# A change to a kernel

A Trainium2 kernel in raw Bass. Each change is traced through the code before it is run; then its result is given, and at the end why.

## The inputs

From the reference program:

~~~python
kernel_name = 'mk_decoder_preln_d2_seqx_r8_8c312d'
~~~

The reference program's inputs, by name, type and shape:

~~~text
x: float32 [4, 256, 256]
ctx_512: float32 [4, 256, 64]
L0_attn_W_Q: float32 [16, 256, 16]
L0_attn_W_K: float32 [16, 256, 16]
L0_attn_W_V: float32 [16, 256, 16]
L0_attn_W_G: float32 [256, 256]
L0_attn_W_O: float32 [256, 256]
L0_attn_gn_weight: float32 [256]
L0_attn_gn_bias: float32 [256]
L0_xattn_W_k: float32 [64, 64]
L0_xattn_b_k: float32 [64]
L0_xattn_ln_gamma: float32 [256]
L0_xattn_ln_beta: float32 [256]
L0_ffn_Wg: float32 [8, 256, 256]
L0_ffn_Wu: float32 [8, 256, 256]
L0_ffn_Wd: float32 [8, 256, 256]
L0_ffn_Wr: float32 [256, 8]
L0_ffn_temperature: float32 [1]
L1_attn_q_w: float32 [2048, 256]
L1_attn_q_b: float32 [2048]
L1_attn_k_w: float32 [2048, 256]
L1_attn_k_b: float32 [2048]
L1_attn_v_w: float32 [2048, 256]
L1_attn_v_b: float32 [2048]
L1_attn_a_w: float32 [16, 256]
L1_attn_a_b: float32 [16]
L1_attn_b_w: float32 [16, 256]
L1_attn_b_b: float32 [16]
L1_attn_og_w: float32 [2048, 256]
L1_attn_o_w: float32 [256, 2048]
L1_attn_o_b: float32 [256]
L1_ffn_gate_W_packed: int32 [2048, 128]
L1_ffn_gate_scales: float32 [2048, 8]
L1_ffn_up_W_packed: int32 [2048, 128]
L1_ffn_up_scales: float32 [2048, 8]
L1_ffn_down_W_packed: int32 [256, 1024]
L1_ffn_down_scales: float32 [256, 64]
~~~

## The kernel

This version passes the check below. Parts that the changes do not touch are left out, as marked.

~~~python
from contextlib import ExitStack
import numpy as np
import concourse.bass as bass
from concourse import mybir
ALU = mybir.AluOpType
ACT = mybir.ActivationFunctionType
AX = mybir.AxisListType
F32 = mybir.dt.float32
F32R = mybir.dt.float32r
BF16 = mybir.dt.bfloat16
I16 = mybir.dt.int16
I32 = mybir.dt.int32
P = 128
B, S, H = 4, 256, 256
T = B * S
# ... lines 16 to 22 left out
KVH, GRP, HD2 = 8, 4, 8
# ... lines 24 to 28 left out
def build_decoder(nc, ins, out):
    with ExitStack() as ctx:
# ... lines 31 to 37 left out
        PS = ctx.enter_context(nc.psum_tensor("PS", [P, 8, 512], F32))
# ... lines 39 to 139 left out
        def layer_norm(ph, parity=False, split=False):
# ... lines 141 to 146 left out
            with nc.Block() as block:
                @block.vector
                def _(dve):
# ... lines 150 to 165 left out
                    if split:
                        for j in range(NT // 2):
                            t = slice(j * 256, (j + 1) * 256)
# ... lines 169 to 219 left out
        with nc.Block() as block:
# ... lines 221 to 231 left out
            def _(pe):
                pe.wait_ge(a_wl, KT)
                def project(i):
                    tok = slice(i * 128, (i + 1) * 128)
                    for j, done in enumerate((a_qk, a_vg)):
# ... lines 237 to 241 left out
                        col = slice(j * 512, (j + 1) * 512)
# ... lines 243 to 265 left out
            def _(act):
                for i in range(NT + 1):
                    if i < NT:
                        r = lambda j: rot[:, i % 2, j * 256:(j + 1) * 256].rearrange("p (n o d) -> p n o d", o=1, d=HD0).to_broadcast([P, NH0, 2, HD0])
                        st = lambda stack: stack[:, i % 2, :].rearrange("p (n c d) -> p n c d", c=4, d=HD0)
                        for j, dst in enumerate((st(Qs)[:, :, 0:3:2, :], st(Ks)[:, :, 0:2, :])):
# ... lines 272 to 286 left out
            def _(dve):
                nc.vector.tensor_copy(identr, ident).then_inc(a_pad, 1)
                dve.wait_ge(ld_a, 16 * N_A)
                for i in range(NT + 1):
                    if i < NT:
# ... lines 292 to 300 left out
                        for j in range(2):
                            c = slice(j * 256, (j + 1) * 256)
# ... lines 303 to 309 left out
                    if i < NT:
                        for j, (stack, low) in enumerate(((Qs, 1), (Ks, 2))):
                            st = stack[:, i % 2, :].rearrange("p (n c d) -> p n c d", c=4, d=HD0)
                            dve.wait_ge(a_hi, 2 * i + j + 1)
                            nc.vector.tensor_tensor(st[:, :, low, :], rot[:, i % 2, j * 256:(j + 1) * 256].rearrange("p (n d) -> p n d", d=HD0),
                                                    st[:, :, 0, :].bitcast(F32), ALU.subtract).then_inc(a_low, 1)
# ... lines 316 to 323 left out
        with nc.Block() as block:
            n3 = lambda ap: ap.rearrange("p (n d) -> p n d", d=HD0)
            @block.gpsimd
            def _(pool):
                both = lambda ap: ap.rearrange("p (o f) -> p o f", o=1).to_broadcast([P, 2, 256])
                for b in range(B):
# ... lines 330 to 336 left out
            def _(pe):
                def scores(b, n):
                    g, r = n // 2, n % 4
                    row = slice(64 * (n % 2), 64 * (n % 2) + 48)
                    m = b * NH0 + n
                    if m >= 4:
                        pe.wait_ge(a_sev, m - 3)
                    nc.tensor.matmul(PS[:, r, 0:256], KTs[row, g, b * 256:b * 256 + 128], QT[row, g, b * 256:b * 256 + 256],
                                     start=True, stop=True)
                    nc.tensor.matmul(PS[:, r, 256:384], KTs[row, g, b * 256 + 128:b * 256 + 256],
                                     QT[row, g, b * 256 + 128:b * 256 + 256], start=True, stop=True).then_inc(a_s, 1)
                def mix(b, n):
                    m = b * NH0 + n
                    pe.wait_ge(a_sev, m + 1)
                    if n == 0 and b >= 2:
                        pe.wait_ge(a_yread, b - 1)
                    y = v3(PS[:, 4 + b % 2, :], 2, 256)
                    col = slice(16 * n, 16 * n + 16)
                    nc.tensor.matmul(y[:, 0, col], sT[:, n % 4, 0:128], v0[:, 2 * b, col], start=True, stop=True)
                    nc.tensor.matmul(y[:, 1, col], sT[:, n % 4, 128:256], v0[:, 2 * b, col], start=True, stop=False)
                    nc.tensor.matmul(y[:, 1, col], sT[:, n % 4, 256:384], v0[:, 2 * b + 1, col],
                                     start=False, stop=True).then_inc(a_pv, 1)
# ... lines 359 to 367 left out
                def project(b):
# ... lines 369 to 373 left out
                    for i in range(2):
                        t = slice(i * 128, (i + 1) * 128)
# ... lines 376 to 380 left out
                total = B * NH0
                for m in range(total + LAG):
                    if m < total:
                        scores(m // NH0, m % NH0)
                    if m >= LAG:
                        mix((m - LAG) // NH0, (m - LAG) % NH0)
# ... lines 387 to 390 left out
                turn(B - 1)
                project(B - 1)
            @block.scalar
            def _(act):
                for b in range(B):
# ... lines 396 to 402 left out
            def _(dve):
# ... lines 404 to 432 left out
                for m in range(B * NH0):
# ... lines 434 to 448 left out
                add(B - 2)
                means(B - 1)
                centre(B - 1)
                variances(B - 1)
                normed(B - 1)
                low(B - 1)
                add(B - 1)
                dve.wait_ge(a_xadd, B)
        layer_norm("B")
# ... lines 458 to 466 left out
            sem(f"b_{n}") for n in ("kv", "kvev", "o", "oev", "sim", "var", "sd", "norm", "max", "exp", "read"))
        with nc.Block() as block:
# ... lines 469 to 482 left out
            def _(pe):
# ... lines 484 to 490 left out
                for b in range(B):
# ... lines 492 to 502 left out
            def _(act):
# ... lines 504 to 506 left out
                for b in range(B):
# ... lines 508 to 577 left out
        with nc.Block() as block:
# ... lines 579 to 599 left out
            def _(pe):
                pe.wait_ge(c_wr, 1)
                for i in range(NT):
                    for k in range(KT):
                        tok = slice(i * 128, (i + 1) * 128)
# ... lines 605 to 607 left out
                def up(u):
                    e, c = cunits[u]
                    for m in range(KT):
# ... lines 611 to 615 left out
                        for j in range(2):
                            for k in range(KT):
                                cols, tok = slice(m * 128, (m + 1) * 128), slice(c * 512, (c + 1) * 512)
# ... lines 619 to 621 left out
                def down(u):
# ... lines 623 to 628 left out
                    for i in range(4):
                        for k in range(KT):
                            tok = slice(i * 128, (i + 1) * 128)
# ... lines 632 to 756 left out
        KS = at(2, "KS", 8192, F32R).rearrange("p (v t) -> p v t", v=KVH)
# ... lines 758 to 780 left out
        with nc.Block() as block:
# ... lines 782 to 784 left out
            def bank(s, turn):
                return PS[:, (9 * s + turn) % 4, :]
            @block.gpsimd
            def _(pool):
                nc.gpsimd.memset(KS.bitcast(F32), 1.0).then_inc(z_clear, 1)
# ... lines 790 to 809 left out
            def _(sp):
                for n in range(3, NH1):
# ... lines 812 to 814 left out
                    if n == 3:
                        sp.wait_ge(z_clear, 1)
                        sp.wait_ge(ctx_stored, 32)
                        for g in range(GRP):
                            for j, part in enumerate((0, 0, 1)):
                                r0 = 32 * g + HD2 * j
                                sp.dma_start(KS[r0:r0 + HD2, :, :].bitcast(F32), ctx_parts[part].rearrange("(v d) t -> d v t", d=HD2)).then_inc(ld_z, 16)
            @block.tensor
            def _(pe):
                pe.wait_ge(d_bw, 1)
                for i in range(NT):
                    for k in range(KT):
                        tok = slice(i * 128, (i + 1) * 128)
# ... lines 828 to 830 left out
                def tile(s, i):
                    n, c = dunits[s]
                    tok = slice((4 * c + i) * 128, (4 * c + i + 1) * 128)
                    out = bank(s, TILE[i])[:, 0:384]
# ... lines 835 to 838 left out
                def gate(s):
                    n, c = dunits[s]
                    tok = slice(c * 512, (c + 1) * 512)
                    for k in range(KT):
                        o = 768 + k * 128
                        last = mm3(bank(s, GATE), (dwh[:, n % 2, o:o + 128], dwl[:, n % 2, o:o + 128]),
                                   (hTh[:, k, tok], hTl[:, k, tok]), k == 0, k == 1)
                    last.then_inc(d_g, 1)
                def turned(s, turn, j, done):
                    for i in range(4):
                        last = nc.tensor.transpose(bank(s, turn)[:, i * 128:(i + 1) * 128],
                                                   tok_qkv[:, (s - 1) % 2, i, j * 128:(j + 1) * 128], ident)
                    last.then_inc(done, 1)
                def out_proj(u):
# ... lines 853 to 856 left out
                    for i in range(4):
                        t = slice(i * 128, (i + 1) * 128)
# ... lines 859 to 861 left out
                for s in range(ND + 2):
# ... lines 863 to 888 left out
                    if 1 <= s <= ND:
                        pe.wait_ge(d_kev, s)
                        pe.wait_ge(d_qev, s)
                        for i in range(4):
                            t = slice(i * 128, (i + 1) * 128)
                            last = nc.tensor.matmul(bank(s, SCORES)[:, t], kT1[:, (s - 1) % 2, t], qT1[:, (s - 1) % 2, t],
# ... lines 895 to 899 left out
                    if 1 <= s <= ND:
                        for i in range(4):
                            t = slice(i * 128, (i + 1) * 128)
                            pe.wait_ge(d_sev, 4 * (s - 1) + i + 1)
                            last = nc.tensor.matmul(bank(s, OUTS)[:, t], tok_qkv[:, (s - 1) % 2, i, 256:384], st1[:, (s - 1) % 2, t],
# ... lines 905 to 907 left out
            def _(act):
# ... lines 909 to 933 left out
                for s in range(ND + 2):
                    if s >= 2:
                        zhigh(s - 2)
                    if 1 <= s <= ND:
# ... lines 938 to 941 left out
                        nc.scalar.copy(kT1[:, (s - 1) % 2, :], bank(s, KEYS)).then_inc(d_kev, 1)
                    if s < ND and dunits[s][1] == 0 and 1 <= dunits[s][0] < NH1 - 1:
                        split(dunits[s][0] + 1)
                    if 1 <= s <= ND:
                        act.wait_ge(d_tq, s)
                        nc.scalar.copy(qT1[:, (s - 1) % 2, :], bank(s, QUERIES)).then_inc(d_qev, 1)
                    if s < ND:
# ... lines 949 to 951 left out
                        nc.scalar.activation(gate1[:, s % 2, :], bank(s, GATE), ACT.Silu).then_inc(d_gev, 1)
            @block.vector
            def _(dve):
# ... lines 955 to 969 left out
                def biased(u, i):
# ... lines 971 to 974 left out
                    nc.vector.tensor_tensor(tok_qkv[:, u % 2, i, :], bank(u, TILE[i])[:, 0:384], qkvb[:, n, :],
# ... lines 976 to 992 left out
                def masked(u):
# ... lines 994 to 997 left out
                    for i in range(4):
                        t = slice(i * 128, (i + 1) * 128)
                        nc.vector.scalar_tensor_tensor(st1[:, u % 2, t], bank(u + 1, SCORES)[:, t], scale_k[:, i:i + 1], mask_chunk[:, t],
                                                       ALU.mult, ALU.mult).then_inc(d_sev, 1)
                def gated(u):
# ... lines 1003 to 1006 left out
                    nc.vector.tensor_tensor(zf[:, u % 2, :], bank(u + 1, OUTS), gate1[:, u % 2, :], ALU.mult).then_inc(d_z1, 1)
# ... lines 1008 to 1032 left out
                dve.wait_ge(d_acc, ND)
                dve.wait_ge(d_x0, 1)
                for j in range(4):
                    nc.vector.tensor_tensor(x[:, 2 * j:2 * j + 2, :], x[:, 2 * j:2 * j + 2, :], v3(PS[:, 4 + j, :], 2, 256),
                                            ALU.add).then_inc(d_xadd, 1)
                dve.wait_ge(d_xadd, 4)
        f_codes = at(90, "f_codes", 6144, I32).rearrange("p (j w) -> p j w", j=8)
        f_scale = at(114, "f_scale", 6144).rearrange("p (j w) -> p j w", j=8)
        sel_raw = at(138, "sel_raw", 2048)
        sel = at(146, "sel", 2048, F32R).rearrange("p (j m) -> p j m", j=16)
        QT1 = at(34, "QT1", 2048, F32R).rearrange("p (v t) -> p v t", v=KVH)
        QT2 = at(42, "QT2", 2048, F32R).rearrange("p (v t) -> p v t", v=KVH)
        mT = at(50, "mT", 256, F32R)
        VS = at(52, "VS", 2048).rearrange("p (i v c) -> p i v c", i=NT, v=KVH)
        OS = v3(at(60, "OS", 512), 2, 256)
        mx = v3(at(62, "mx", 128), 2, 64)
        rden = v3(at(63, "rden", 64), 2, 32)
        on = at(64, "on", 512)
        PT = v4(at(66, "PT", 6144), 3, GRP, 512)
        SCALE2 = 1.0 / float(np.sqrt(HD2))
        e_ld, e_sel, e_vs = sem("e_ld"), sem("e_sel"), sem("e_vs")
        with nc.Block() as block:
            @block.sync
            def _(sp):
                sp.dma_start(sel_raw, ins["sel"]).then_inc(e_ld, 16)
                sp.dma_start(f_codes, ins["codes"]).then_inc(ld_f, 16)
                for blk in range(8):
                    sp.dma_start(f_scale[16 * blk:16 * blk + 16, :, :],
                                 ins["scales"][blk:blk + 1, :].to_broadcast([16, 6144]).rearrange("p (j w) -> p j w", j=8)).then_inc(ld_f, 16)
            @block.gpsimd
            def _(pool):
                nc.gpsimd.memset(VS, 0.0).then_inc(e_vs, 1)
                nc.gpsimd.memset(mT.bitcast(F32), 0.0).then_inc(e_vs, 1)
                pool.wait_ge(e_vs, 2)
                nc.gpsimd.memset(VS[:, :, :, HD2:HD2 + 1], 1.0).then_inc(e_vs, 1)
                nc.gpsimd.tensor_copy(VS[:, :, :, 0:HD2], ctx_s[:].rearrange("p i (v d) -> p i v d", d=HD2)).then_inc(e_vs, 1)
                pool.wait_ge(e_ld, 16)
                nc.gpsimd.tensor_copy(sel.rearrange("p j m -> p (j m)"), sel_raw).then_inc(e_sel, 1)
        layer_norm("E", split=True)
        e_t, e_tr, e_s, e_sr, e_nm, e_mt, e_pv, e_os, e_tp, e_on = (
            sem(f"e_{n}") for n in ("t", "tr", "s", "sr", "nm", "mt", "pv", "os", "tp", "on"))
        e_oread, e_x = sem("e_oread"), sem("e_x")
        with nc.Block() as block:
            NE = B * KVH
            turns_of = [4]
            for b in range(B):
                turns_of.append(turns_of[-1] + 1 + 4 + (4 if b + 1 < B else 0) + 4 * KVH)
            def turn_mt(b):
                return turns_of[b]
            def turn_q2(b, j):
                return turns_of[b] + 1 + j
            def turn_q1(b, j):
                return j if b == 0 else turns_of[b - 1] + 5 + j
            def turn_st(b, kv, g):
                return turns_of[b + 1] - 4 * KVH + 4 * kv + g
            def t_bank(k):
                return PS[:, 3 + k % 3, :]
            @block.tensor
            def _(pe):
                def take(k):
                    if k >= 3:
                        pe.wait_ge(e_tr, k - 2)
                    return t_bank(k)
                def stack1(b):
                    tok = slice(b * 256, (b + 1) * 256)
                    for j in range(4):
                        bank = take(turn_q1(b, j))
                        for kv in (2 * j, 2 * j + 1):
                            o = bank[:, (kv % 2) * 256:(kv % 2) * 256 + 256]
                            nc.tensor.matmul(o, sel[:, kv % 4, :], hTh[:, kv // 4, tok], start=True, stop=False)
                            last = nc.tensor.matmul(o, sel[:, 4 + kv % 4, :], hTl[:, kv // 4, tok], start=False, stop=True)
                        last.then_inc(e_t, 1)
                def stack2(b):
                    tok = slice(b * 256, (b + 1) * 256)
                    pe.wait_ge(e_tr, turn_mt(b) + 1)
                    for j in range(4):
                        bank = take(turn_q2(b, j))
                        for kv in (2 * j, 2 * j + 1):
                            o = bank[:, (kv % 2) * 256:(kv % 2) * 256 + 256]
                            nc.tensor.matmul(o, sel[:, kv % 4, :], hTh[:, kv // 4, tok], start=True, stop=False)
# ... lines 1113 to 1158 stand in the diff
                        pe.wait_ge(e_oread, m // 2)
                    for tt in range(2):
                        o = (m % 2) * 256 + tt * 128
                        last = nc.tensor.transpose(PS[:, 7, o:o + 128], OS[:, m % 2, tt * 128:(tt + 1) * 128], ident)
                    last.then_inc(e_tp, 1)
                pe.wait_ge(e_sel, 1)
                pe.wait_ge(e_vs, 4)
# ... lines 1166 to 1172 stand in the diff
                        mix(b * KVH - 2)
                        turn(b * KVH - 3)
                    stack2(b)
                    if b:
                        mix(b * KVH - 1)
                        turn(b * KVH - 2)
                    if b + 1 < B:
# ... lines 1180 to 1190 stand in the diff
                turn(NE - 3)
                mix(NE - 1)
                turn(NE - 2)
                turn(NE - 1)
            @block.scalar
            def _(act):
                def stacked(dst, k, j):
                    act.wait_ge(e_t, k + 1)
                    nc.scalar.copy(dst[:, 2 * j:2 * j + 2, :], v3(t_bank(k), 2, 256)).then_inc(e_tr, 1)
                def outputs(m):
                    act.wait_ge(e_pv, m + 1)
                    if m >= 2:
                        act.wait_ge(e_tp, m - 1)
                    nc.scalar.copy(OS[:, m % 2, :], PS[:, 6, 0:256]).then_inc(e_os, 1)
                for j in range(4):
                    stacked(QT1, turn_q1(0, j), j)
                for b in range(B):
                    act.wait_ge(e_t, turn_mt(b) + 1)
                    nc.scalar.activation(mT[0:32, :], t_bank(turn_mt(b))[0:32, 0:256], ACT.Copy, scale=-1.0).then_inc(e_tr, 1)
                    if b:
                        outputs(b * KVH - 3)
                        outputs(b * KVH - 2)
                    for j in range(4):
                        stacked(QT2, turn_q2(b, j), j)
                    if b:
                        outputs(b * KVH - 1)
                    if b + 1 < B:
                        for j in range(4):
                            stacked(QT1, turn_q1(b + 1, j), j)
                    for kv in range(KVH):
                        m = b * KVH + kv
                        if m >= 3:
                            act.wait_ge(e_pv, m - 2)
                        for g in range(GRP):
                            k = turn_st(b, kv, g)
                            act.wait_ge(e_t, k + 1)
                            nc.scalar.activation(PT[:, m % 3, g, :], t_bank(k), ACT.Exp, scale=SCALE2).then_inc(e_tr, 1)
                            if g == 1 and kv >= 3:
                                outputs(m - 3)
                outputs(NE - 3)
                outputs(NE - 2)
                outputs(NE - 1)
            @block.vector
            def _(dve):
                L = lambda inst: link(dve, "v", s_vec, inst)
                def maxima(b, kv):
                    for g in range(GRP):
                        k = (b * KVH + kv) * GRP + g
                        dve.wait_ge(e_s, k + 1)
                        if kv == 0 and g == 0 and b >= 2:
                            dve.wait_ge(e_t, turn_mt(b - 2) + 1)
                        h = mx[:, b % 2, :].rearrange("p (t h) -> p t h", t=2)[:, :, GRP * kv + g]
                        nc.vector.tensor_reduce(h, v3(PS[:, k % 3, :], 2, 256), AX.X, ALU.max).then_inc(e_sr, 1)
                def finish(j):
                    m = 2 * j
                    b, kv = m // KVH, m % KVH
                    dve.wait_ge(e_tp, m + 2)
                    o = PS[:, 7, :].rearrange("p (a t g c) -> p a t g c", a=2, t=2, g=GRP)
                    for a in range(2):
                        r = rden[:, a, 0:8].rearrange("p (t g o) -> p t g o", t=2, o=1)
                        L(nc.vector.reciprocal(r, o[:, a, :, :, HD2:HD2 + 1]))
                        n4 = on[:, a * 64:(a + 1) * 64].rearrange("p (t g d) -> p t g d", t=2, g=GRP)
                        inst = nc.vector.tensor_tensor(n4, o[:, a, :, :, 0:HD2], r.to_broadcast([P, 2, GRP, HD2]), ALU.mult)
                        if a == 1:
                            inst.then_inc(e_oread, 1)
                            dve.wait_ge(e_oread, j + 1)
                        else:
                            L(inst)
                    for a in range(2):
                        c0 = 32 * (kv + a)
                        xs = x[:, 2 * b:2 * b + 2, c0:c0 + 32]
                        nc.vector.tensor_tensor(xs, xs, v3(on[:, a * 64:(a + 1) * 64], 2, 32), ALU.add).then_inc(e_x, 1)
                    dve.wait_ge(e_x, 2 * j + 2)
                for kv in range(KVH):
                    maxima(0, kv)
                for b in range(B):
                    if b:
                        finish(b * KVH // 2 - 2)
                    for kv in range(KVH):
                        m = b * KVH + kv
                        if b + 1 < B:
                            maxima(b + 1, kv)
                        if kv == 4 or kv == 6 or (b and kv == 2):
                            finish((m - 4) // 2)
                finish(NE // 2 - 2)
                finish(NE // 2 - 1)
        layer_norm("F", parity=True, split=True)
        NW = 2 * 768
        code = at(0, "f_code", 768, I16)
        sign = at(3, "f_sign", 768, I16)
        lin = at(6, "f_lin", 768, BF16)
        val = v3(at(9, "f_val", 1536, BF16), 2, NW)
        wf = at(15, "f_wf", 1536)
        fwh = v3(at(21, "f_wh", 3072, F32R), 2, NW)
        fwl = v3(at(33, "f_wl", 3072, F32R), 2, NW)
        gel = v3(at(45, "f_gel", 1024), 2, 512)
        hf = v3(at(49, "f_hf", 1024), 2, 512)
        hh = v3(at(53, "f_hh", 1536, F32R), 3, 512)
        hl = v3(at(59, "f_hl", 1536, F32R), 3, 512)
        NSTEP = NB // 2
        f_val, f_wf, f_wh, f_wl = (sem(f"f_{n}") for n in ("val", "wf", "wh", "wl"))
        f_g, f_gel, f_hid, f_hh, f_hl, f_dn, f_add, f_out = (sem(f"f_{n}") for n in ("g", "gel", "hid", "hh", "hl", "dn", "add", "out"))
        with nc.Block() as block:
            funits = [(n, c) for n in range(NB) for c in range(2)]
            NF = len(funits)
            @block.gpsimd
            def _(pool):
                for j in range(NSTEP):
                    pool.wait_ge(f_val, j + 1)
                    if j >= 1:
                        pool.wait_ge(f_wh, j)
                        pool.wait_ge(f_wl, j)
                    nc.gpsimd.tensor_tensor(wf.rearrange("p (y w) -> p y w", y=2), val[:, j % 2, :].rearrange("p (y w) -> p y w", y=2),
                                            f_scale[:, j:j + 1, :].to_broadcast([P, 2, 768]), ALU.mult).then_inc(f_wf, 1)
                    pool.wait_ge(f_wh, j + 1)
                    nc.gpsimd.tensor_tensor(fwl[:, j % 2, :], wf, fwh[:, j % 2, :].bitcast(F32), ALU.subtract).then_inc(f_wl, 1)
            @block.tensor
            def _(pe):
                def w(part, n, which, k):
                    o = k * 768 + which * 256 + (n % 2) * 128
                    return part[:, (n // 2) % 2, o:o + 128]
                def up(u):
# ... lines 1313 to 1316 left out
                    tok = slice(c * 512, (c + 1) * 512)
# ... lines 1318 to 1322 left out
                def down(u):
# ... lines 1324 to 1326 left out
                    for i in range(4):
                        t = slice(i * 128, (i + 1) * 128)
# ... lines 1329 to 1362 left out
            def _(dve):
                L = lambda inst: link(dve, "v", s_vec, inst)
                dve.wait_ge(ld_f, 16 * 9)
                def dequant(j):
# ... lines 1367 to 1369 left out
                    for parity in range(2):
                        sl = slice(768 * parity, 768 * parity + 768)
# ... lines 1372 to 1411 left out
def shape_constants():
# ... lines 1413 to 1433 left out
    for q in range(4):
        for g in range(GRP):
            for d in range(HD2):
                row = 32 * q + HD2 * g + d
                sel[row, q, 32 * g + d] = sel[row, q, 32 * g + 16 + d] = 1.0
                sel[row, 4 + q, 32 * g + 8 + d] = 1.0
    for kv in range(KVH):
        for g in range(GRP):
            sel[GRP * kv + g, 8 + kv, 32 * g + 24] = 1.0
    return consts, tab.astype(np.float32), sel.reshape(P, 16 * P)
def kernel(**inputs):
# ... lines 1445 to 1448 left out
    heads = lambda w: w.transpose(1, 0, 2)
    even_odd = lambda w: [heads(w)[:, :, j::2].reshape(H, P) for j in range(2)]
# ... lines 1451 to 1456 left out
    arrays = {
        "x": a["x"].reshape(NT, P, H).transpose(1, 0, 2),
        "consts": consts, "rot_tab": rot_tab, "sel": sel,
        "wqkvg": kp(np.concatenate(even_odd(a["L0_attn_W_Q"]) + even_odd(a["L0_attn_W_K"])
                                   + [heads(a["L0_attn_W_V"]).reshape(H, 256), a["L0_attn_W_G"]], 1)),
# ... lines 1462 to 1485 left out
    return r.results[0]["out_x"].transpose(1, 0, 2).reshape(B, S, H)
~~~

## The check

Each version is built for the chip and then run in the instruction-level simulator with its race detector on. The run must end, and the outputs must be finite and agree with the reference within bounds. A version can fail by a data race, a semaphore race, a deadlock, NaN or inf, wrong values, a read of memory that it has not written, or a refusal by the build. The simulator fills memory that was never written with NaN and refuses most reads of bytes that still belong to an earlier tile. The race detector takes semaphore waits and drains, with what follows from them, as order. Queue order serves between TensorE's matmuls and transposes, except in the row-tile case below; on another engine it does not order a compute instruction's write after an earlier compute instruction's read, whatever the distance. It also counts as data races, when nothing orders them, two engines on one PSUM bank and 32-partition quadrant, reads included; two matmuls from different row tiles of one tiling mode into one bank and quadrant; and two Pool instructions in which different Q7 cores both read or both write the same 16 partitions, the cores being counted from each operand's start partition. A wait on an engine's compute instruction covers its earlier compute instructions. Most reads of SBUF or PSUM bytes last written under another tensor's name are refused, padding included.

## Change 1, to the kernel above

~~~diff
--- before.py
+++ after.py
@@ -1113,46 +1113,45 @@
                             nc.tensor.matmul(o, sel[:, 4 + kv % 4, :], hTl[:, kv // 4, tok], start=False, stop=False)
                             last = nc.tensor.matmul(o, sel[:, 8 + kv, :], mT, start=False, stop=True)
                         last.then_inc(e_t, 1)
-                def scores(b, kv):
-                    if kv == 0:
+                def scores(b, kv, g):
+                    if kv == 0 and g == 0:
                         pe.wait_ge(e_tr, turn_q1(b, 3) + 1)
-                    for g in range(GRP):
-                        k = (b * KVH + kv) * GRP + g
-                        if k >= 3:
-                            pe.wait_ge(e_sr, k - 2)
-                        row = slice(32 * g, 32 * g + 32)
-                        for tt in range(2):
-                            last = nc.tensor.matmul(PS[:, k % 3, tt * 256:(tt + 1) * 256], QT1[row, kv, tt * 128:(tt + 1) * 128],
-                                                    KS[row, kv, b * 256:(b + 1) * 256], start=True, stop=True)
-                        last.then_inc(e_s, 1)
+                    k = (b * KVH + kv) * GRP + g
+                    if k >= 3:
+                        pe.wait_ge(e_sr, k - 2)
+                    row = slice(32 * g, 32 * g + 32)
+                    for tt in range(2):
+                        last = nc.tensor.matmul(PS[:, k % 3, tt * 256:(tt + 1) * 256], QT1[row, kv, tt * 128:(tt + 1) * 128],
+                                                KS[row, kv, b * 256:(b + 1) * 256], start=True, stop=True)
+                    last.then_inc(e_s, 1)
                 def maxima(b):
                     pe.wait_ge(e_sr, (b + 1) * KVH * GRP)
                     bank = take(turn_mt(b))
                     for tt in range(2):
                         last = nc.tensor.transpose(bank[0:32, tt * 128:(tt + 1) * 128], mx[:, b % 2, tt * 32:(tt + 1) * 32], ident)
                     last.then_inc(e_t, 1)
-                def scores_t(b, kv):
-                    if kv == 0:
+                def scores_t(b, kv, g):
+                    if kv == 0 and g == 0:
                         pe.wait_ge(e_tr, turn_q2(b, 3) + 1)
-                    for g in range(GRP):
-                        bank = take(turn_st(b, kv, g))
-                        row = slice(32 * g, 32 * g + 32)
-                        for st in range(2):
-                            s0 = b * 256 + st * 128
-                            last = nc.tensor.matmul(bank[:, st * 256:(st + 1) * 256], KS[row, kv, s0:s0 + 128], QT2[row, kv, :],
-                                                    start=True, stop=True)
-                        last.then_inc(e_t, 1)
-                def mix(m):
+                    bank = take(turn_st(b, kv, g))
+                    row = slice(32 * g, 32 * g + 32)
+                    for st in range(2):
+                        s0 = b * 256 + st * 128
+                        last = nc.tensor.matmul(bank[:, st * 256:(st + 1) * 256], KS[row, kv, s0:s0 + 128], QT2[row, kv, :],
+                                                start=True, stop=True)
+                    last.then_inc(e_t, 1)
+                def mix(m, heads=range(GRP)):
                     b, kv = m // KVH, m % KVH
-                    pe.wait_ge(e_tr, turn_st(b, kv, 3) + 1)
-                    if m >= 1:
-                        pe.wait_ge(e_os, m)
-                    for g in range(GRP):
+                    for g in heads:
+                        pe.wait_ge(e_tr, turn_st(b, kv, g) + 1)
+                        if m >= 1 and g == 0:
+                            pe.wait_ge(e_os, m)
                         for st in range(2):
                             last = nc.tensor.matmul(PS[32 * g:32 * g + 32, 6, 0:256], VS[:, 2 * b + st, kv, :],
                                                     PT[:, m % 3, g, st * 256:(st + 1) * 256], start=st == 0, stop=st == 1,
                                                     tile_position=(0, 32 * g))
-                    last.then_inc(e_pv, 1)
+                        if g == GRP - 1:
+                            last.then_inc(e_pv, 1)
                 def turn(m):
                     pe.wait_ge(e_os, m + 1)
                     if m % 2 == 0 and m:
@@ -1166,7 +1165,8 @@
                 pe.wait_ge(ld_z, 16 * 12)
                 stack1(0)
                 for kv in range(KVH):
-                    scores(0, kv)
+                    for g in range(GRP):
+                        scores(0, kv, g)
                 for b in range(B):
                     maxima(b)
                     if b:
@@ -1180,11 +1180,12 @@
                         stack1(b + 1)
                     for kv in range(KVH):
                         m = b * KVH + kv
-                        scores_t(b, kv)
-                        if b + 1 < B:
-                            scores(b + 1, kv)
-                        if kv >= 2:
-                            mix(m - 2)
+                        for g in range(GRP):
+                            scores_t(b, kv, g)
+                            if b + 1 < B:
+                                scores(b + 1, kv, g)
+                            if kv >= 2:
+                                mix(m - 2, (g,))
                         if kv >= 3 or (b and kv == 2):
                             turn(m - 3)
                 mix(NE - 2)
~~~

### Trace

1. The hunks, in order.
- `scores(b, kv, g)` loses its head loop. It touches banks 0-2 (`k % 3`), `e_sr`, `e_s` and a wait on `e_tr` that is now taken only at kv = 0, g = 0.
- `scores_t(b, kv, g)` loses its head loop as well. It touches banks 3-5 through `take`, with `e_tr` and `e_t`.
- `mix(m, heads=range(GRP))` waits for `e_tr` per head and takes the `e_os` wait at g == 0. It increments `e_pv` only at g == 3. It touches bank 6, `VS` and `PT`.
- The prologue calls `scores(0, kv, g)` over all g.
- The main loop now goes head by head: `scores_t`, `scores` of the next batch, then `mix(m - 2, (g,))`.

2. Prologue. The nested loops give k = 0, 1, ..., 31 for b = 0, the numbers the old loop gave. At k = 3 the wait is `e_sr >= 1`, and at k = 31 it is `e_sr >= 29`. The Vector stream runs `maxima(0, kv)` for all eight kv in the same k order. The `e_tr` wait stands before the first read of `QT1`. This part is unchanged in effect.

3. Turn numbers. `turns_of[0]` is 4 and `turns_of[1]` is 4 + 1 + 4 + 4 + 32 = 45. For b = 0, the q1 turns are 0..3, mt is 4, q2 is 5..8, q1 of batch 1 is 9..12, and `turn_st(0, kv, g)` = 13 + 4·kv + g, ending at 44. The new loop still issues `scores_t` in rising kv, g order, so PE's `e_t` increments stay in turn order.

4. Does the per-head wait in `mix` cover what it reads? Head g reads `PT[:, m % 3, g, :]`, which the Scalar engine writes with turn `turn_st(b, kv, g)`, incrementing `e_tr`. All `e_tr` increments come from that one stream in turn order, so `turn_st + 1` means that head's write has finished. For m = 0, g = 0 the value is 14 and the writer is turn 13. The read is ordered.

5. Is `PT` overwritten too early? At step m the Scalar engine waits for `e_pv >= m - 2`, so mix(m - 3) has finished. `e_pv` comes from the g = 3 matmul of each mix, and the Trainium skill (TensorE page) says matmuls complete in program order, so it covers g = 0..2. Slot m % 3 is free. A head-wise mix(m - 2) reads slot (m - 2) % 3, a different slot.

6. Bank 6. The heads write column tiles 32·g, so partitions 32g..32g+31, with `start=st == 0` per quadrant. The skill's PSUM page makes the zero region bank by quadrant, so the heads do not clear each other's bits, and interleaving matmuls into banks 0-5 between them touches nothing in bank 6. The reader `outputs` takes `PS[:, 6, 0:256]` after `e_pv`. The next mix's first write needs `e_os >= m`, taken at g == 0. Heads 1..3 follow it on the same queue, so they are also held by it.

7. Row tiles. Head g of `scores` writes bank k % 3, and the bank's previous user is k - 3, whose reader is awaited through `e_sr >= k - 2`. `take(k)` gives the same for banks 3-5 through `e_tr >= k - 2`. Two different row tiles therefore never meet in one bank without a wait between them.

8. The `e_os` wait has moved in relative position, so the question is whether its supplier can still run. The main loop at step m calls `mix(m - 2, (g,))`, and at g = 0 this executes `pe.wait_ge(e_os, m - 2)` when m - 2 >= 1. `e_os` is incremented once per `outputs`, in order 0, 1, 2, ..., so the value m - 2 means `outputs(m - 3)` has finished.

9. Where is `outputs(m - 3)` issued? In the Scalar stream, inside the head loop of step m: `act.wait_ge(e_t, k + 1)`, then the Exp, then `if g == 1 and kv >= 3: outputs(m - 3)`. It therefore comes after the Exp of head 1 at step m, which needs PE's `scores_t(b, kv, 1)`.

10. First trips, b = 0. At m = 0 and 1 there is no mix; PE issues turns 13..20, and the Scalar engine drains them. At m = 2, PE issues turn 21, then `scores(1, 0 + 2, 0)`, then mix(0, (0,)). This waits for `e_tr >= 14` and skips `e_os` because m = 0. Heads 1..3 follow, turns 22..24, and `e_pv` becomes 1. No `outputs` is due at kv = 2 and none is needed. This step completes.

11. m = 3, kv = 3. PE calls `scores_t(0, 3, 0)`: turn 25, so `e_t` becomes 26. `scores(1, 3, 0)` has k = 44 in batch-1 counting (32 + 12) and waits for `e_sr >= 42`. The Vector stream supplies that: `maxima(1, kv)` for kv = 0..2 reaches k = 43, with no `finish` before kv = 4. Then mix(1, (0,)) waits for `e_tr >= turn_st(0, 1, 0) + 1` = 18, which is met, and for `e_os >= 1`.

12. Scalar stream at m = 3: `e_pv >= 1` is met. At g = 0 it waits for `e_t >= 26`, met, and `e_tr` becomes 26. At g = 1, k = 26, it waits for `e_t >= 27`. Turn 26 is `scores_t(0, 3, 1)`, which stands behind PE's blocked mix(1, (0,)). `outputs(0)`, the only source of `e_os = 1`, stands behind this g = 1 wait.

13. Could another instruction supply either value? In the printed block `e_t` is incremented only by PE and `e_os` only by `outputs`. The earlier Scalar lines issue no `outputs` for b = 0, since those calls are under `if b:`. The Vector stream finishes `maxima(1, 3)` head 0 and then waits for `e_s` from PE, so it adds nothing. In the old order all four `scores_t` heads preceded mix, and the cycle was absent.

14. Remaining places. The tail calls `mix(NE - 2)` and `mix(NE - 1)` use the default range of four heads and would be ordered as before; `turn(m - 3)` stays after the head loop. These are never reached. Operands and names are the old ones, and no space changes.

15. Weighing. The data accesses examined are ordered, by steps 4 to 7. The cycle PE (`e_os >= 1`) to Scalar (`e_t >= 27`) to PE is fixed by program order on both queues and does not depend on timing. It is met at the fourth kv of the first batch, before any later result. The forecast is a hang.

Verdict before the run: it deadlocks (chance of passing: 2 in 100).

### Result

The version deadlocked.

~~~text
DeadlockException: Deadlock detected!
simulate(): machine quiescent with 56 timeline(s) still parked — deadlock:
  core 0 I-10096: parked on SemWait { wait: SyncWait { sync_type: semaphore, id: 213, ant_name: Some("e_t"), wait_mode: sem_ge_imm, wait_value: Some(27), wait_reg: None }, receive_overhead_ns: 8 }
  core 0 I-10586: parked on SemWait { wait: SyncWait { sync_type: semaphore, id: 215, ant_name: Some("e_s"), wait_mode: sem_ge_imm, wait_value: Some(46), wait_reg: None }, receive_overhead_ns: 7 }
[cut]
~~~

## Trying a fix

Steps 12 and 13 hold: Scalar is parked on `e_t` 27, Vector on `e_s` 46 (batch 1, kv 3, head 1); PE's entry is cut. `outputs(m - 3)` must precede any wait for head 1; issuing it after head 0's Exp preserves the head-wise PE order.

~~~diff
--- before.py
+++ after.py
@@ -1227,5 +1227,5 @@
                             act.wait_ge(e_t, k + 1)
                             nc.scalar.activation(PT[:, m % 3, g, :], t_bank(k), ACT.Exp, scale=SCALE2).then_inc(e_tr, 1)
-                            if g == 1 and kv >= 3:
+                            if g == 0 and kv >= 3:
                                 outputs(m - 3)
                 outputs(NE - 3)
~~~

Head 0's turn precedes `mix(m - 2, (0,))` on PE, so Scalar can reach `outputs(m - 3)`. Its `e_pv >= m - 2` comes from the previous step, and its `e_tp` wait needs `turn(m - 5)`, issued two steps earlier. Counts, banks and slots stay the same, and kv = 2 and the tail have their outputs already. Vector's `finish` calls wait only for turns PE can reach. The remaining risk is a race hidden by the hang. Chance of passing: 93 in 100.

The patched version passed the check.

The run confirms that the one-line patch cures the deadlock and keeps PE's head-wise order; it was not run on a chip. Scalar now copies bank 6 before head 1's Exp instead of after it. The forecast's "issued two steps earlier" fails at kv = 3 of later batches: there `turn(b * KVH - 2)` is issued before the batch's kv loop.

## Why change 1 failed

The deciding rule comes from the code: each wait's only supplier sits behind the other wait, in program order on both queues. In the kernel before the change, `scores_t(b, kv)` issued all four heads before `mix(m - 2)`, so Scalar could pass head 1 and reach `outputs(m - 3)`. The Trainium skill (debugging hangs) lists unsatisfiable waits as a hang cause, so a chip would hang too; not run.

The trace in hindsight. The trace's forecast was right. Step 12 decided it, with step 13 excluding other suppliers of `e_t` and `e_os`, and both hold. The result settles the doubt raised in step 8, whether the supplier of `e_os` can still run. The ordering arguments of steps 4 to 7 concern accesses that the failing run stopped too early to exercise fully; the patched version keeps those lines and passed. No deciding step rested on left-out lines, and no second fault showed.

To carry over. When a change interleaves work of two stages on one queue, check each wait that moved ahead of work once issued before it: find its supplier on the other engine and see whether that supplier stands, directly or through further waits, behind work that this queue has not yet issued.
